# A change to a kernel

A Trainium2 kernel in Tile for eight cores. Each change is traced through the code before it is run; then its result is given, and at the end why.

## The inputs

From the reference program:

~~~python
kernel_name = 'mk_macaron_d1_jaxref_r8_27e66d'
~~~

The reference program's inputs, by name, type and shape, before any split over the cores:

~~~text
L0_attn_x: bfloat16 [8, 256, 256]
L0_attn_w_q: bfloat16 [256, 256]
L0_attn_w_k: bfloat16 [256, 256]
L0_attn_w_v: bfloat16 [256, 256]
L0_attn_w_o: bfloat16 [256, 256]
L0_attn_gate: bfloat16 [1]
L0_attn_memories: bfloat16 [4, 256, 256]
L0_attn_memory_norms: bfloat16 [4, 256]
L0_ffn_w_gate: bfloat16 [256, 64]
L0_ffn_w_shared_up: bfloat16 [256, 128]
L0_ffn_w_shared_down: bfloat16 [64, 256]
L0_ffn_w_up: bfloat16 [64, 256, 64]
L0_ffn_w_down: bfloat16 [64, 32, 256]
~~~

## The kernel

This version passes the check below.

~~~python
import concourse.tile as tile
from concourse import bass, mybir
from concourse.replica_groups import get_cc_xor_peer_info
from contextlib import ExitStack
BF = mybir.dt.bfloat16
F32 = mybir.dt.float32
ACT = mybir.ActivationFunctionType
OP = mybir.AluOpType
AX = mybir.AxisListType
GROUPS = [list(range(8))]
def input_shard_spec():
    return {"L0_attn_x": (("core_a", "core_b", "hbm"), None, None)}
class K:
    def __init__(self, tc, ins, outs):
        self.turn = 0
        self.tc, self.nc, self.outs = tc, tc.nc, outs
        self.ins = {k: v[tuple(slice(None) for _ in v.shape)] for k, v in ins.items()}
    def ps(self, shape, dtype=F32, name="ps", b=None):
        if b is None:
            k, self.turn = self.turn, (self.turn + 1) % 8
        else:
            k = (self.base + b) % 8
        return self.psum.tile(shape, dtype, name=name, tag=f"b{k}")
    def mm(self, out, lhsT, rhs, start, stop=True):
        return self.nc.tensor.matmul(out, lhsT, rhs, start=start, stop=stop, skip_group_check=True)
    def loads(self):
        nc, ins = self.nc, self.ins
        W = self.wp
        self.x0 = W.tile([128, 2, 256], BF, name="x0")
        nc.sync.dma_start(out=self.x0[:], in_=ins["L0_attn_x"].flatten_outer_dims().rearrange("(t p) c -> p t c", p=128))
        self.wg = W.tile([128, 2, 64], BF, name="wg")
        nc.scalar.dma_start(out=self.wg[:], in_=ins["L0_ffn_w_gate"].rearrange("(p j) e -> p j e", j=2))
        self.wut, self.wu, self.wd = [], [], []
        up = ins["L0_ffn_w_up"].rearrange("(a e) (p j) h -> a p e (j h)", a=2, j=4)
        for q in range(8):
            if q % 2 == 0:
                t2 = W.tile([128, 8, 4, 64], BF, name=f"wu{q}")
                for a in range(2):
                    nc.sync.dma_start(out=t2[64 * a:64 * a + 64].rearrange("p e j h -> p e (j h)"), in_=up[a, :, 4 * q:4 * q + 8, :])
            self.wut.append(t2[:, 4 * (q % 2):4 * (q % 2) + 4])
            self.wu.append(W.tile([128, 4, 2, 4, 32], BF, name=f"wr{q}"))
        self.wsu = W.tile([128, 4, 128], BF, name="wsu")
        for a in range(2):
            nc.sync.dma_start(out=self.wsu[64 * a:64 * a + 64], in_=ins["L0_ffn_w_shared_up"].rearrange("(p j) e -> p j e", j=4))
        self.wsd = W.tile([128, 256], BF, name="wsd")
        nc.vector.memset(self.wsd[64:128, :], 0.0)
        nc.sync.dma_start(out=self.wsd[0:64, :], in_=ins["L0_ffn_w_shared_down"])
        down = ins["L0_ffn_w_down"].rearrange("(a q e) h c -> a (e h) q c", a=2, e=4)
        for q in range(2):
            t = W.tile([128, 2, 4, 256], BF, name=f"wd{q}")
            for a in range(2):
                nc.sync.dma_start(out=t[:, a], in_=down[a, :, 4 * q:4 * q + 4, :])
            self.wd.append(t)
        self.wn = {n: W.tile([128, 2, 256], BF, name="n" + n) for n in ("w_q", "w_k", "w_v", "w_o")}
        for n in ("w_q", "w_k", "w_v"):
            self.load_weight(n)
        self.gate = W.tile([128, 1], BF, name="gate")
        nc.sync.dma_start(out=self.gate[:], in_=ins["L0_attn_gate"].unsqueeze(0).to_broadcast([128, 1]))
        self.nrm = W.tile([4, 256], BF, name="nrm")
        nc.sync.dma_start(out=self.nrm[:], in_=ins["L0_attn_memory_norms"])
        self.mem = W.tile([128, 4, 2, 256], BF, name="mem")
    def load_weight(self, n):
        pat = "(p t) c -> p t c" if n == "w_o" else "(t p) c -> p t c"
        self.nc.sync.dma_start(out=self.wn[n][:], in_=self.ins["L0_attn_" + n].rearrange(pat, p=128))
    def load_attention(self):
        self.load_weight("w_o")
        self.nc.sync.dma_start(out=self.mem[:], in_=self.ins["L0_attn_memories"].rearrange("m (t p) e -> p m t e", p=128))
    def relay(self, q):
        eng = self.nc.gpsimd if q in (1, 3, 5, 6, 7) else self.nc.vector
        for v in range(2):
            eng.tensor_copy(out=self.wu[q][:, :, v], in_=self.wut[q][:, :, :, 32 * v:32 * v + 32].rearrange("p e j h -> p j e h"))
    def consts(self):
        nc, C = self.nc, self.cp
        g = nc.gpsimd
        U32 = mybir.dt.uint32
        self.junk = C.tile([128, 512], BF, name="junk")
        nc.vector.memset(self.junk[:].bitcast(U32), 0x3C003C00)
        self.pid = nc.vector.partition_id()
        self.eps = C.tile([128, 1], F32, name="eps")
        nc.vector.memset(self.eps[:], 1e-5)
        self.eps4 = C.tile([128, 1], F32, name="eps4")
        nc.vector.memset(self.eps4[:], 4e-5)
        self.neg1 = C.tile([128, 1], F32, name="neg1")
        nc.vector.memset(self.neg1[:], -1.0)
        one = C.tile([128, 128], F32, name="one")
        g.memset(one[:], 1.0)
        self.ones32 = one
        self.mean32 = C.tile([128, 128], F32, name="mean32")
        nc.vector.memset(self.mean32[:], 1.0 / 256)
        self.id32 = C.tile([128, 128], F32, name="id32")
        g.affine_select(out=self.id32[:], in_=one[:], pattern=[[-1, 128]], compare_op=OP.is_equal, fill=0.0, base=0, channel_multiplier=1)
        tri = C.tile([8, 8], BF, name="tri")
        g.affine_select(out=tri[:], in_=one[0:8, 0:8], pattern=[[1, 8]], compare_op=OP.is_gt, fill=0.0, base=0, channel_multiplier=-1)
        self.id = C.tile([128, 128], BF, name="idb")
        g.tensor_copy(out=self.id[:], in_=self.id32[:])
        self.id2 = C.tile([128, 128], BF, name="id2")
        nc.vector.tensor_scalar_mul(out=self.id2[:], in0=self.id32[:], scalar1=2.0)
        self.um = C.tile([128, 257], BF, name="um")
        g.memset(self.um[:, 128:257], 1.0)
        g.affine_select(out=self.um[:, 0:128], in_=one[:], pattern=[[1, 128]], compare_op=OP.is_gt, fill=0.0, base=0, channel_multiplier=-1)
        self.onesb = self.um[:, 256:257]
        self.tri = tri
        self.wm = C.tile([32, 2, 256], BF, name="wm")
        self.negb = C.tile([128, 128], BF, name="negb")
        nc.vector.memset(self.negb[:], -1.0)
        self.hs = C.tile([128, 256], BF, name="hs")
        nc.vector.memset(self.hs[64:128, :], 0.0)
    def consts2(self):
        nc, C = self.nc, self.cp
        g = nc.gpsimd
        U32 = mybir.dt.uint32
        one = self.ones32
        NEG = -1.0e9
        zero = C.tile([128, 128], BF, name="zero")
        g.memset(zero[:], 0.0)
        self.mqk = C.tile([128, 128], BF, name="mqk")
        self.mkq = C.tile([128, 128], BF, name="mkq")
        g.affine_select(out=self.mqk[:], in_=zero[:], pattern=[[-1, 128]], compare_op=OP.is_ge, fill=NEG, base=0, channel_multiplier=1)
        g.affine_select(out=self.mkq[:], in_=zero[:], pattern=[[1, 128]], compare_op=OP.is_ge, fill=NEG, base=0, channel_multiplier=-1)
        self.aug = C.tile([128, 1], F32, name="aug")
        a4 = C.tile([128, 4], F32, name="a4")
        g.affine_select(out=a4[:], in_=one[:, 0:4], pattern=[[-32, 4]], compare_op=OP.is_equal, fill=0.0, base=-16, channel_multiplier=1)
        self.a4 = a4
        self.wqp = C.tile([128, 2, 16, 32], BF, name="wqp")
        g.memset(self.wqp[:].bitcast(U32), 0)
        self.wkp = C.tile([128, 2, 16, 32], BF, name="wkp")
        g.memset(self.wkp[:].bitcast(U32), 0)
        self.negm = [C.tile([128, n, 4, 32], BF, name=f"negm{k}") for k, n in enumerate((4, 2, 2))]
        for t in self.negm:
            g.memset(t[:].bitcast(U32), 0)
        self.vaug = C.tile([128, 2, 16, 17], BF, name="vaug")
        g.memset(self.vaug[:, :, :, 16], 1.0)
    def bank(self, dtype=F32, name="b", b=None):
        return self.ps([128, 512 if dtype == F32 else 1024], dtype, name=name, b=b)[:]
    def busy(self, p, n):
        for k in range(n):
            self.mm(p, self.id[:], self.junk[:, 0:p.shape[-1]], start=True)
    def warm(self, n):
        p = self.bank(name="wu")
        for k in range(n):
            self.mm(p, self.junk[:, 0:128], self.junk[:], start=(k == 0))
    def attn_weights(self, names, b=None):
        nc, C = self.nc, self.cp
        ps = {}
        for n in names:
            src = self.wn[n]
            q = self.bank(BF, name="wT", b=b)
            p = q[:, 0:512].rearrange("p (j c) -> p j c", j=2)
            for j in range(2):
                for t in range(2):
                    blk = src[:, t, j::2] if n != "w_o" else src[:, t, j * 128:(j + 1) * 128]
                    nc.tensor.transpose(p[:, j, t * 128:(t + 1) * 128], blk, self.id[:])
            if n == "w_v":
                self.nT = C.tile([128, 2, 4], BF, name="nT")
                self.nTs = C.tile([128, 2, 4], BF, name="nTs")
                for t in range(2):
                    nc.tensor.transpose(q[:, 512 + 4 * t:516 + 4 * t], self.nrm[:, t * 128:(t + 1) * 128], self.id[0:4, 0:4])
                norms = q[:, 512:520].rearrange("p (t m) -> p t m", t=2)
            ps[n] = p
        def evacuate():
            for n, p in ps.items():
                if n == "w_q":
                    self.wqT = C.tile([128, 2, 256], BF, name="wqT")
                    nc.scalar.activation(out=self.wqp[:, :, :, 0:16], in_=p.rearrange("p j (h d) -> p j h d", d=16), func=ACT.Copy, scale=0.25)
                    nc.scalar.copy(out=self.wqT[:], in_=p)
                elif n == "w_k":
                    nc.scalar.copy(out=self.wkp[:, :, :, 0:16], in_=p.rearrange("p j (h d) -> p j h d", d=16))
                elif n == "w_v":
                    self.wvT = C.tile([128, 2, 256], BF, name="wvT")
                    nc.scalar.copy(out=self.wvT[:], in_=p)
                    nc.scalar.copy(out=self.nT[:], in_=norms)
                    nc.scalar.activation(out=self.nTs[:], in_=norms, func=ACT.Copy, scale=1.0 / 256)
                else:
                    self.woT = C.tile([128, 2, 256], BF, name="woT")
                    nc.scalar.copy(out=self.woT[:].rearrange("p j (c t) -> p j t c", t=2), in_=p.rearrange("p j (t c) -> p j t c", t=2))
        return evacuate
    def gates(self):
        nc, C = self.nc, self.cp
        self.g = C.tile([128, 2], F32, name="g")
        nc.scalar.activation(out=self.g[:, 0:1], in_=self.gate[:], func=ACT.Exp, scale=-1.0)
        nc.scalar.activation(out=self.g[:, 1:2], in_=self.gate[:], func=ACT.Exp, scale=1.0)
    def finish_gates(self):
        nc = self.nc
        nc.vector.tensor_reduce(out=self.aug[:], in_=self.a4[:], axis=AX.X, op=OP.add)
        nc.vector.tensor_scalar_add(out=self.g[:], in0=self.g[:], scalar1=1.0)
        nc.vector.reciprocal(out=self.g[:], in_=self.g[:])
    def stats(self, x, t):
        nc, S = self.nc, self.sp
        if t == 0:
            self.st = S.tile([128, 2, 6], F32, name="st")
            self.mv = S.tile([128, 2, 2], F32, name="mv")
            self.rs = S.tile([128, 2], F32, name="rs")
        nc.vector.bn_stats(out=self.st[:, t, :], in_=x)
        nc.vector.bn_aggr(out=self.mv[:, t, :], in_=self.st[:, t, :])
    def rstd(self, t, eps=None):
        nc = self.nc
        nc.scalar.activation(out=self.rs[:, t:t + 1], in_=self.mv[:, t, 1:2], func=ACT.Ln, bias=(eps or self.eps)[:])
        nc.scalar.activation(out=self.rs[:, t:t + 1], in_=self.rs[:, t:t + 1], func=ACT.Exp, scale=-0.5)
    def xhat(self, out, x, mv, rs, t):
        self.nc.vector.tensor_scalar(out=out, in0=x, scalar1=mv[:, t, 0:1], scalar2=rs[:, t:t + 1], op0=OP.subtract, op1=OP.mult)
    def raw_transpose(self, x, first):
        nc, S = self.nc, self.sp
        if first:
            p = self.bank(BF, name="xr")
            for t in range(2):
                for j in range(2):
                    nc.tensor.transpose(p[:, 256 * j + 128 * t:256 * j + 128 * t + 128], x[:, t, j::2], self.id[:])
            xr = S.tile([128, 2, 256], BF, name="xr")
            nc.scalar.copy(out=xr[:], in_=p[:, 0:512].rearrange("p (j c) -> p j c", j=2))
            return xr
        xr = S.tile([128, 2, 256], F32, name="xr32")
        ps = [self.bank(name="xr") for t in range(2)]
        for t in range(2):
            for j in range(2):
                nc.tensor.transpose(ps[t][:, 128 * j:128 * j + 128], x[:, t, j::2], self.id32[:])
        for t in range(2):
            nc.scalar.copy(out=xr[:, :, t * 128:(t + 1) * 128], in_=ps[t][:, 0:256].rearrange("p (j c) -> p j c", j=2))
        return xr
    def norm_ffn(self, x):
        nc, S = self.nc, self.sp
        xnb = S.tile([128, 2, 256], BF, name="xnb")
        xT = S.tile([128, 4, 256], BF, name="xT")
        pb = [self.bank(BF, name="xTp") for t in range(2)]
        for t in range(2):
            self.xhat(xnb[:, t], x[t], self.mv, self.rs, t)
            for j in range(4):
                for a in range(2):
                    nc.tensor.transpose(pb[t][64 * a:64 * a + 64, 128 * j:128 * j + 128], xnb[:, t, j::4], self.id[:])
        for t in range(2):
            nc.scalar.copy(out=xT[:, :, t * 128:(t + 1) * 128], in_=pb[t][:, 0:512].rearrange("p (j c) -> p j c", j=4))
        self.hrs = S.tile([128, 2], F32, name="hrs")
        nc.gpsimd.tensor_scalar_mul(out=self.hrs[:], in0=self.rs[:], scalar1=0.5)
        return xT
    def norm_attn(self, acc, x1):
        nc, S = self.nc, self.sp
        xn = [S.tile([128, 256], BF, name=f"xna{t}") for t in range(2)]
        xT = [S.tile([128, 2, 128], BF, name=f"xTa{t}") for t in range(2)]
        def hat(t):
            self.xhat(xn[t][:], acc[t], self.mv, self.rs, t)
        def half(t):
            nc.vector.tensor_scalar_mul(out=x1[:, t, :], in0=acc[t], scalar1=0.5)
        def transpose(t, p=None):
            p = self.bank(BF, name="xTp", b=7) if p is None else p
            for j in range(2):
                nc.tensor.transpose(p[:, 128 * j:128 * j + 128], xn[t][:, j::2], self.id[:])
            nc.scalar.copy(out=xT[t][:], in_=p[:, 0:256].rearrange("p (j c) -> p j c", j=2))
        return hat, half, transpose, xT
    def logits(self, xr, first, between=None):
        nc, S = self.nc, self.sp
        b = self.bank(name="gate")
        lg = b[:, 0:128].rearrange("p (t e) -> p t e", t=2)
        if first:
            self.ncs = self.cp.tile([128, 64], F32, name="ncs")
            for j in range(2):
                self.mm(b[:, 128:192], self.negb[:], self.wg[:, j, :], start=(j == 0))
        for t in range(2):
            for j in range(2):
                self.mm(lg[:, t, :], xr[:, j, t * 128:(t + 1) * 128] if first else xr[t][:, j, :], (self.wg if first else self.wg32)[:, j, :], start=(not first and t == 0 and j == 0))
        xT = between() if between else None
        if first:
            self.relay(0)
            self.relay(1)
            nc.vector.tensor_copy(out=self.ncs[:], in_=b[:, 128:192])
        z = [S.tile([128, 64], F32, name=f"z{t}") for t in range(2)]
        for t in range(2):
            nc.vector.scalar_tensor_tensor(out=z[t][:], in0=self.ncs[:], scalar=self.mv[:, t, 0:1], in1=lg[:, t, :], op0=OP.mult, op1=OP.add)
        return (xT, z) if between else z
    def best(self, z, t):
        nc, S = self.nc, self.sp
        if t == 0:
            self.top = [S.tile([128, 8], F32, name=f"top{k}") for k in range(2)]
            self.mask = [S.tile([128, 64], BF, name=f"mask{k}") for k in range(2)]
        nc.vector.max(out=self.top[t][:], in_=z)
    def chosen(self, z, t):
        self.nc.vector.tensor_scalar(out=self.mask[t][:], in0=z, scalar1=self.top[t][:, 5:6], scalar2=None, op0=OP.is_ge)
    def open_counts(self, li):
        allc = self.sp.tile([8, 64], BF, name=f"allc{li}")
        stack = ExitStack()
        cc = stack.enter_context(self.tc.collective(replica_groups=GROUPS, shared_outs=[allc[:]], sems=1))
        self.counts = (allc, stack, cc)
    def ffn(self, x, z, xT, li, out_dt, tail):
        nc, S = self.nc, self.sp
        first = li == 0
        allc, stack, cc = self.counts
        hrs = self.hrs
        banks = {}
        h = [S.tile([128, 2, 256], BF, name=f"h{kk}") for kk in range(8)]
        def up(kk, t=None):
            if kk not in banks:
                banks[kk] = [self.bank(name=f"up{a}") for a in range(2)]
            ps, wu = banks[kk], self.wu[kk]
            c0, c1 = (0, 256) if t is None else (128 * t, 128 * t + 128)
            for gv in range(2):
                for j in range(4):
                    for a in range(2):
                        r = slice(64 * a, 64 * a + 64)
                        self.mm(ps[a][:, 256 * gv + c0:256 * gv + c1], wu[r, j, gv].rearrange("p e h -> p (e h)"), xT[r, j, c0:c1], start=(gv == 0 and j == 0 and t != 1), stop=(j == 3))
        def silu(kk, direct=False):
            sg = S.tile([128, 2, 256], BF, name="sg", bufs=3)
            for a in range(2):
                nc.scalar.activation(out=sg[:, a], in_=banks[kk][a][:, 0:256], func=ACT.Silu)
                if direct:
                    nc.vector.tensor_mul(out=h[kk][:, a], in0=sg[:, a], in1=banks[kk][a][:, 256:512])
            if direct:
                return
            vb = S.tile([128, 2, 256], BF, name="vb", bufs=3)
            for a in range(2):
                nc.scalar.copy(out=vb[:, a], in_=banks[kk][a][:, 256:512])
            nc.vector.tensor_mul(out=h[kk][:], in0=sg[:], in1=vb[:])
        if not first:
            self.second()
            up(0, 0)
        s = S.tile([128, 2, 64], F32, name="s")
        top, mask = self.top, self.mask
        ws = S.tile([128, 2, 64], F32, name="ws")
        den = S.tile([128, 2], F32, name="den")
        w = S.tile([128, 2, 64], BF, name="w")
        def count():
            cp = self.bank(name="cp")[0:1, 0:64]
            for t in range(2):
                self.mm(cp, self.onesb, mask[t][:], start=(t == 0))
            cnt = S.tile([1, 64], BF, name=f"cnt{li}")
            nc.vector.tensor_copy(out=cnt[:], in_=cp)
            inc = cc.remote_dma_broadcast_einops(allc[:], cnt[:], remote_sem=cc.sems[0], repeat="R p f -> S (R p) f")
            return inc
        if not first:
            inc = count()
            self.keep()
        if first:
            nc.scalar.preload_act_table_set("silu_and_others")
        for t in range(2):
            nc.scalar.activation(out=s[:, t, :], in_=z[t][:], func=ACT.Tanh, scale=hrs[:, t:t + 1])
        up(0, None if first else 1)
        if first:
            inc = count()
        if first:
            self.relay(2)
            self.relay(3)
            self.relay(5)
            self.relay(6)
        up(1)
        for t in range(2):
            nc.vector.scalar_tensor_tensor(out=ws[:, t, :], in0=s[:, t, :], scalar=1.0000001, in1=mask[t][:], op0=OP.add, op1=OP.mult, accum_out=den[:, t:t + 1])
        nc.vector.reciprocal(out=den[:], in_=den[:])
        for t in range(2):
            nc.vector.tensor_scalar_mul(out=w[:, t, :], in0=ws[:, t, :], scalar1=den[:, t:t + 1])
        if first:
            self.relay(4)
        wbs = S.tile([128, 8, 2, 256], BF, name="wbs")
        def capacity():
            cc.wait_inc(cc.sems[0], inc, acquire=[allc[:]])
            stack.close()
            if tail is not None:
                tail(None, None)
            self.mm(self.pp, self.ind[:].to_broadcast([8, 128]), allc[:].unsqueeze(1).to_broadcast([8, 2, 64]), start=False)
            nc.vector.scalar_tensor_tensor(out=w[:], in0=self.pp, scalar=128.0, in1=w[:], op0=OP.is_lt, op1=OP.mult)
        def spread_weights():
            wm = self.wm
            for a in range(2):
                for t in range(2):
                    nc.tensor.transpose(self.pw[0:32, 256 * a + 128 * t:256 * a + 128 * t + 128], w[:, t, 32 * a:32 * a + 32], self.id[:])
            nc.scalar.copy(out=wm[:].rearrange("e a c -> e (a c)"), in_=self.pw[0:32, 0:512])
            for kk in range(8):
                (nc.gpsimd if kk in (1, 4, 7) else nc.sync).dma_start(out=wbs[:, kk].rearrange("p a c -> p (a c)"), in_=wm[4 * kk:4 * kk + 4].rearrange("e a c -> e (a c)").unsqueeze(1).to_broadcast([4, 32, 512]))
            if first:
                self.load_attention()
                self.consts2()
        def position():
            self.pp = self.bank(name="pp")[:, 0:128].rearrange("p (t e) -> p t e", t=2)
            self.pw = self.bank(BF, name="pw")
            self.mm(self.pp[:, 0, :], self.um[:, 0:128], mask[0][:], start=True, stop=False)
            self.mm(self.pp[:, 1, :], self.um[:, 128:256], mask[0][:], start=False, stop=False)
            self.mm(self.pp[:, 1, :], self.um[:, 0:128], mask[1][:], start=False, stop=False)
        if not first:
            position()
            silu(0, True)
            capacity()
        up(2)
        if not first:
            spread_weights()
        if first:
            silu(0, True)
        if first:
            position()
        silu(1, True)
        up(3)
        if first:
            self.relay(7)
            self.wg32 = self.cp.tile([128, 2, 64], F32, name="wg32")
            nc.gpsimd.tensor_copy(out=self.wg32[:], in_=self.wg[:])
            self.ind = self.cp.tile([8, 1], BF, name="ind")
            nc.vector.tensor_copy(out=self.ind[:], in_=self.tri[:, bass.ds(self.pid, 1)])
        silu(2, True)
        if first:
            capacity()
        up(4)
        if first:
            spread_weights()
        def weigh(kk):
            (nc.gpsimd if not first and kk in (0, 2, 4) else nc.vector).tensor_mul(out=h[kk][:], in0=h[kk][:], in1=wbs[:, kk])
        silu(3, True)
        up(5)
        silu(4, True)
        up(6)
        weigh(0)
        silu(5, True)
        up(7)
        weigh(1)
        silu(6)
        weigh(2)
        self.base = self.turn
        sh = [self.bank(name=f"sh{a}") for a in range(2)]
        for j in range(4):
            for a in range(2):
                r = slice(64 * a, 64 * a + 64)
                self.mm(sh[a][0:64, 0:256], self.wsu[r, j, 64 * a:64 * a + 64], xT[r, j, :], start=(j == 0), stop=(j == 3))
        weigh(3)
        silu(7)
        if first:
            evacuate = self.attn_weights(["w_k", "w_q", "w_v"])
        acc = [self.bank(name=f"acc{t}")[:, 0:256] for t in range(2)]
        sgs = S.tile([64, 256], BF, name="sgs")
        nc.scalar.activation(out=sgs[:], in_=sh[1][0:64, 0:256], func=ACT.Silu)
        nc.scalar.preload_act_table_set("natural_log_exp_and_others")
        if first:
            self.gates()
            evacuate()
        for kk in (4, 5, 6):
            weigh(kk)
        nc.vector.tensor_mul(out=self.hs[0:64, :], in0=sgs[:], in1=sh[0][0:64, 0:256])
        weigh(7)
        if first:
            for t in range(2):
                self.mm(acc[t], self.id2[:], x[:, t, :], start=True, stop=False)
        def down(kk, t):
            for m in range(2):
                self.mm(acc[t], h[kk][:, m, t * 128:(t + 1) * 128], self.wd[kk // 4][:, m, kk % 4, :], start=(not first and kk == 0 and m == 0), stop=(kk == 7 and m == 1))
        y = S.tile([128, 2, 256], out_dt, name=f"y{li}")
        if not first:
            for kk in range(6):
                down(kk, 0)
            for kk in range(3):
                down(kk, 1)
        for t in range(2):
            for kk in range(0 if first else (6, 3)[t], 8):
                down(kk, t)
                if kk == 6:
                    self.mm(acc[t], self.hs[:, t * 128:(t + 1) * 128], self.wsd[:], start=False, stop=False)
                if t == 1 and kk == 6 and first:
                    norm[2](0)
            if first:
                if t == 0:
                    pre = [self.ps([128, 4, 128], name="sc", b=k) for k in (0, 1, 4)]
                    blocks = self.mqk[:].unsqueeze(1).to_broadcast([128, 4, 128])
                    nc.vector.tensor_copy(out=pre[0][:], in_=blocks)
                if t == 1:
                    self.attn_weights(["w_o"], 5)()
                self.stats(acc[t], t)
                self.rstd(t, self.eps4)
                if t == 0:
                    self.finish_gates()
                    norm = self.norm_attn(acc, y)
                    norm[0](0)
                    norm[1](0)
                    for p in pre[1:]:
                        nc.scalar.copy(out=p[:], in_=blocks)
            else:
                nc.vector.scalar_tensor_tensor(out=y[:, t, :], in0=acc[t], scalar=0.5, in1=x[:, t, :], op0=OP.mult, op1=OP.add)
                tail(y, t)
        if first:
            return self.attention(norm, y, pre)
        return acc, y
    def attention(self, norm, x1, pre):
        nc, S = self.nc, self.sp
        hat, half, transpose, xT = norm
        ROWS = [slice(32 * j, 32 * j + 32) for j in range(4)]
        B2, B3, B4, B5, B6, B0, B1, B7 = range(8)
        q = [S.tile([128, 4, 128], BF, name=f"q{t}") for t in range(2)]
        k = [S.tile([128, 4, 128], BF, name=f"k{t}") for t in range(2)]
        qa = [S.tile([128, n, 128], BF, name=f"qa{c}") for c, n in enumerate((4, 2, 2))]
        pr = [[S.tile([128, 4, 128], BF, name=f"pr{c}{j}") for j in range(4)] for c in range(3)]
        loc = [S.tile([128, 16, 16], BF, name=f"loc{t}") for t in range(2)]
        sb, eb = {}, {}
        def project(w, t, b):
            p = self.ps([128, 4, 128], name="pj", b=b)
            for i in range(4):
                for j in range(2):
                    self.mm(p[:, i, :], w[:, j, 4 * i:4 * i + 4, :].rearrange("p a b -> p (a b)"), xT[t][:, j, :], start=(i == 0 and j == 0))
            return p
        def take(o, p, vector=False):
            if vector:
                nc.vector.tensor_scalar_add(out=o, in0=p, scalar1=self.aug[:])
            else:
                nc.scalar.activation(out=o, in_=p, func=ACT.Identity, bias=self.aug[:])
        def mask(into, c, j, b, m):
            p = self.ps([128, 4, 128], name="sc", b=b)
            into[c, j] = p
            o = p[:] if c == 0 else p[:, 1::2, :]
            n = 4 if c == 0 else 2
            self.mm(o, self.id[:], m[:].unsqueeze(1).to_broadcast([128, n, 128]), start=True, stop=False)
        def s_score(c, js):
            if c == 0:
                for i in range(4):
                    for j in js:
                        r = ROWS[j]
                        self.mm(sb[c, j][:, i, :], q[0][r, i, :], k[0][r, i, :], start=False)
                return
            for i in range(2):
                for kt in range(2):
                    for j in js:
                        r, e = ROWS[j], 2 * (c - 1) + i
                        self.mm(sb[c, j][:, 2 * i + kt, :], q[1][r, e, :], k[kt][r, e, :], start=False)
        def rowmax(c, js):
            for j in js:
                p = sb[c, j][:] if c == 0 else sb[c, j][:].rearrange("p (i a) b -> p i (a b)", i=2)
                nc.vector.tensor_reduce(out=self.negm[c][:, :, j, 16], in_=p, axis=AX.X, op=OP.max, negate=True)
        def fold(c, b):
            n = 4 if c == 0 else 2
            shared = not isinstance(b, int)
            p = b if shared else self.ps([128, n, 128], name="qa", b=b)
            self.mm(p[:, 0:n, :], self.id[:], q[0][:] if c == 0 else q[1][:, 2 * c - 2:2 * c, :], start=True, stop=False)
            for i in range(n):
                self.mm(p[:, i, :], self.negm[c][:, i].rearrange("p a b -> p (a b)"), self.id[:], start=False)
            return lambda: nc.scalar.copy(out=qa[c][:], in_=p[:, 0:n, :])
        def e_score(c, js, banks=None):
            if banks:
                for j, b in zip(js, banks):
                    eb[c, j] = self.ps([128, 4, 128], name="sc", b=b)
            for i in range(4 if c == 0 else 2):
                for kt in range(1 if c == 0 else 2):
                    for j in js:
                        r = ROWS[j]
                        self.mm(eb[c, j][:, i if c == 0 else 2 * i + kt, :], k[kt][r, i if c == 0 else 2 * (c - 1) + i, :], qa[c][r, i, :], start=(c < 2 and i == 0 and kt == 0))
        def exps(c, js):
            for j in js:
                nc.scalar.activation(out=pr[c][j][:], in_=eb[c, j][:], func=ACT.Exp)
        def affine(c):
            for j in range(4):
                blk = pr[c][j][:] if c == 0 else pr[c][j][:, 1::2, :]
                nc.gpsimd.affine_select(out=blk, in_=blk, pattern=[[0, 4 if c == 0 else 2], [1, 128]], compare_op=OP.is_ge, fill=0.0, base=0, channel_multiplier=-1)
        def values(c, av, start, js=range(4)):
            n = 4 if c == 0 else 2
            for j in js:
                for i in range(n):
                    h = 4 * (i if c == 0 else 2 * (c - 1) + i) + j
                    for kt in range(1 if c == 0 else 2):
                        self.mm(av[:, h, :], pr[c][j][:, i if c == 0 else 2 * i + kt, :], self.vaug[:, kt, h, :], start=(start and j == 0 and i == 0 and kt == 0))
        def divide(t, av, hs):
            rs = S.tile([128, 16], F32, name=f"rsum{t}")
            n = hs.stop - hs.start
            nc.vector.reciprocal(out=rs[:, hs], in_=av[:, hs, 16])
            nc.vector.tensor_mul(out=loc[t][:, hs, :], in0=av[:, hs, 0:16], in1=rs[:, hs].unsqueeze(2).to_broadcast([128, n, 16]))
        for j in range(3):
            sb[0, j] = pre[j]
        pk = project(self.wkp, 0, B5)
        take(k[0][:], pk[:], True)
        pq = project(self.wqp, 0, B4)
        hat(1)
        take(q[0][:], pq[:])
        half(1)
        mask(sb, 0, 3, B0, self.mqk)
        vp = self.ps([128, 2, 256], name="vpp", b=B5)
        def v_project(t):
            for j in range(2):
                self.mm(vp[:, t, :], xT[t][:, j, :], self.wvT[:, j, :], start=(t == 0 and j == 0))
        xhl = [[S.tile([128, 256], BF, name=f"xhl{t}{k}") for k in range(2)] for t in range(2)]
        xr = [S.tile([128, 2, 2, 128], BF, name=f"xr{t}") for t in range(2)]
        def parts(t):
            nc.gpsimd.tensor_copy(out=xhl[t][0][:], in_=x1[:, t, :])
            nc.gpsimd.tensor_sub(out=xhl[t][1][:], in0=x1[:, t, :], in1=xhl[t][0][:])
        def turn(t, p):
            for m in range(2):
                for j in range(2):
                    nc.tensor.transpose(p[:, m, j, :], xhl[t][m][:, j::2], self.id[:])
        for t in range(2):
            parts(t)
        both = self.bank(BF, name="both", b=B7)
        xp = both[:, 256:768].rearrange("p (m j c) -> p m j c", m=2, j=2)
        turn(0, xp)
        v_project(0)
        transpose(1, both)
        nc.scalar.copy(out=xr[0][:], in_=xp)
        qf = self.ps([128, 2, 256], name="qf", b=B1)
        nc.vector.memset(qf[:], 1.0)
        s_score(0, range(4))
        pk = project(self.wkp, 1, B4)
        take(k[1][:], pk[:])
        pq = project(self.wqp, 1, B7)
        take(q[1][:], pq[:])
        rowmax(0, range(4))
        for t in range(2):
            for m in range(2):
                for j in range(2):
                    self.mm(qf[:, m, t * 128:(t + 1) * 128], self.wqT[:, j, m * 128:(m + 1) * 128], xT[t][:, j, :], start=False)
        sig = S.tile([128, 2, 256], BF, name="sig")
        sums = S.tile([128, 2], F32, name="sums")
        em = S.tile([128, 2, 256], F32, name="em")
        nc.scalar.activation(out=em[:], in_=qf[:], func=ACT.Exp, bias=self.neg1[:])
        for d in range(2):
            nc.vector.scalar_tensor_tensor(out=sig[:, d, :], in0=em[:, d, :], scalar=1.0, in1=qf[:, d, :], op0=OP.min, op1=OP.max, accum_out=sums[:, d:d + 1])
        shl = [S.tile([128, 2], BF, name=f"shl{m}") for m in range(2)]
        nc.gpsimd.tensor_copy(out=shl[0][:], in_=sums[:])
        nc.gpsimd.tensor_sub(out=shl[1][:], in0=sums[:], in1=shl[0][:])
        v_project(1)
        nc.scalar.activation(out=self.vaug[:, :, :, 0:16], in_=vp[:].rearrange("p t (h d) -> p t h d", d=16), func=ACT.Copy, scale=self.g[:, 1:2])
        SB = [B4, B2, B3, B7]
        for j in range(4):
            mask(sb, 1, j, SB[j], self.mqk)
        s_score(1, range(4))
        fold(0, B6)()
        rowmax(1, [0, 1])
        rec = S.tile([128, 8], F32, name="rec")
        mx = S.tile([128, 1], F32, name="mx")
        we = S.tile([128, 4], F32, name="we")
        wsum = S.tile([128, 1], F32, name="wsum")
        coef = S.tile([128, 2, 4], BF, name="coef")
        wogs = [S.tile([128, 2, 64], BF, name=f"wog{m}") for m in range(2)]
        p = self.ps([128, 4, 128], name="sc", b=B0)
        eb[0, 2] = p
        self.busy(p[:].rearrange("p a b -> p (a b)"), 2)
        for j, b in ((0, B6), (1, B1), (3, B5)):
            eb[0, j] = self.ps([128, 4, 128], name="sc", b=b)
        e_score(0, range(4))
        rp = self.bank(name="rp", b=B4)
        rl = rp[:, 64:68]
        for t in range(2):
            for d in range(2):
                self.mm(rp[:, 4 * t:4 * t + 4], sig[:, d, t * 128:(t + 1) * 128], self.nT[:, d, :], start=(t == 0 and d == 0))
        for m in range(2):
            for d in range(2):
                self.mm(rl, shl[m][:, d:d + 1].to_broadcast([128, 128]), self.nTs[:, d, :], start=False)
        exps(0, [0, 1])
        rowmax(1, [2])
        nc.vector.tensor_reduce(out=mx[:], in_=rl, axis=AX.X, op=OP.max, negate=True)
        nc.vector.tensor_scalar_max(out=rec[:], in0=rp[:, 0:8], scalar1=1e-6)
        exps(0, [2])
        nc.scalar.activation(out=we[:], in_=rl, func=ACT.Exp, bias=mx[:], accum_out=wsum[:])
        rowmax(1, [3])
        SB = [B2, B3, B4, B7]
        p = self.ps([128, 4, 128], name="sc", b=B2)
        sb[2, 0] = p
        self.busy(p[:].rearrange("p a b -> p (a b)"), 1)
        self.mm(p[:, 1::2, :], self.id[:], self.mqk[:].unsqueeze(1).to_broadcast([128, 2, 128]), start=True, stop=False)
        mask(sb, 2, 1, B3, self.mqk)
        s_score(2, (0, 1))
        fold(1, B6)()
        exps(0, [3])
        affine(0)
        for j in (2, 3):
            mask(sb, 2, j, SB[j], self.mqk)
        s_score(2, (2, 3))
        rowmax(2, [0])
        nc.vector.reciprocal(out=rec[:], in_=rec[:])
        nc.vector.reciprocal(out=wsum[:], in_=wsum[:])
        rowmax(2, [1])
        nc.vector.tensor_scalar(out=we[:], in0=we[:], scalar1=wsum[:], scalar2=self.g[:, 0:1], op0=OP.mult, op1=OP.mult)
        rowmax(2, [2])
        nc.vector.tensor_mul(out=coef[:], in0=rec[:].rearrange("p (t m) -> p t m", t=2), in1=we[:].unsqueeze(1).to_broadcast([128, 2, 4]))
        rowmax(2, [3])
        EB = [B1, B0, B6, B5]
        e_score(1, (0, 1), EB[0:2])
        e_score(1, (2, 3), EB[2:4])
        exps(1, range(4))
        affine(1)
        self.open_counts(1)
        self.every = [S.tile([128, 7, 256], BF, name=f"every{t}") for t in range(2)]
        for e in self.every:
            nc.gpsimd.memset(e[:].bitcast(mybir.dt.uint32), 0)
        av0f = self.bank(name="av0", b=B2)
        av0 = av0f[:, 0:272].rearrange("p (h d) -> p h d", d=17)
        values(0, av0, True)
        wog = av0f[:, 384:512].rearrange("p (d e) -> p d e", d=2)
        for d in range(2):
            for t in range(2):
                self.mm(wog[:, d, :], self.wn["w_o"][:, t, d * 128:(d + 1) * 128], self.wg[:, t, :], start=False)
        cpn = []
        for t in range(2):
            p = self.ps([128, 4, 128], name="cpn", b=(B3, B4)[t])
            for m in range(4):
                self.mm(p[:, m, :], coef[:, t, m:m + 1].to_broadcast([128, 128]), self.id[:], start=(m == 0))
            cpn.append(p)
        fold(2, B7)()
        for j in range(4):
            mask(eb, 2, j, EB[j], self.mkq)
        e_score(2, range(4))
        cb = [S.tile([128, 4, 128], BF, name=f"cb{t}") for t in range(2)]
        sgc = [S.tile([128, 2, 4, 128], BF, name=f"sgc{t}") for t in range(2)]
        nc.vector.tensor_copy(out=cb[0][:], in_=cpn[0][:])
        nc.scalar.copy(out=cb[1][:], in_=cpn[1][:])
        exps(2, range(4))
        av1f = self.bank(name="av1", b=B3)
        av1 = av1f[:, 0:272].rearrange("p (h d) -> p h d", d=17)
        comb = [self.ps([128, 2, 128], name=f"comb{t}", b=(B7, EB[0])[t]) for t in range(2)]
        cT = [S.tile([128, 2, 128], BF, name=f"cT{t}") for t in range(2)]
        ops = [self.bank(name="op", b=(B4, EB[2])[t]) for t in range(2)]
        def spread(t):
            for d in range(2):
                nc.vector.tensor_mul(out=sgc[t][:, d], in0=cb[t][:], in1=sig[:, d:d + 1, t * 128:(t + 1) * 128].to_broadcast([128, 4, 128]))
        def residual(t):
            nc.scalar.copy(out=ops[t][:, 0:256], in_=x1[:, t, :])
        def memory(t, dts=range(2)):
            for dt in dts:
                for m in range(4):
                    for d in range(2):
                        self.mm(comb[t][:, dt, :], self.mem[:, m, d, dt * 128:(dt + 1) * 128], sgc[t][:, d, m, :], start=(dt == 0 and m == 0 and d == 0), stop=False)
        def locT(t, dt):
            self.mm(comb[t][:, dt, :], loc[t][:, 8 * dt:8 * dt + 8, :].rearrange("p a b -> p (a b)"), self.id[:], start=False)
        def plain_logits(t):
            for m in range(2):
                for j in range(2):
                    self.mm(lg[t], xr[t][:, m, j, :], self.wg[:, j, :], start=(m == 0 and j == 0), stop=False)
        def output(t):
            for dt in range(2):
                self.mm(ops[t][:, 0:256], cT[t][:, dt, :], self.woT[:, dt, :], start=False, stop=(dt == 1))
        def output_logits(t):
            for m in range(2):
                for dt in range(2):
                    self.mm(lg[t], cT[t][:, dt, :], wogs[m][:, dt, :], start=False)
        spread(0)
        divide(0, av0, slice(0, 16))
        spread(1)
        residual(0)
        residual(1)
        memory(0)
        values(1, av1, True)
        locT(0, 0)
        locT(0, 1)
        nc.vector.tensor_copy(out=wogs[0][:], in_=wog)
        divide(1, av1, slice(0, 8))
        nc.vector.tensor_copy(out=cT[0][:], in_=comb[0][:])
        memory(1, (0,))
        values(2, av1, False)
        divide(1, av1, slice(8, 16))
        nc.vector.tensor_sub(out=wogs[1][:], in0=wog, in1=wogs[0][:])
        memory(1, (1,))
        output(0)
        locT(1, 0)
        locT(1, 1)
        nc.scalar.copy(out=cT[1][:], in_=comb[1][:])
        lg = [self.bank(name="lg", b=b)[:, 0:64] for b in (EB[1], B7)]
        z = [S.tile([128, 64], F32, name=f"z{t}") for t in range(2)]
        def gate(t):
            nc.vector.scalar_tensor_tensor(out=z[t][:], in0=self.ncs[:], scalar=self.mv[:, t, 0:1], in1=lg[t], op0=OP.mult, op1=OP.add)
            self.best(z[t][:], t)
        self.stats(ops[0][:, 0:256], 0)
        self.rstd(0)
        plain_logits(0)
        output_logits(0)
        gate(0)
        output(1)
        xp = self.bank(BF, name="xp", b=B2)[:, 0:512].rearrange("p (m j c) -> p m j c", m=2, j=2)
        turn(1, xp)
        nc.scalar.copy(out=xr[1][:], in_=xp)
        idle = self.bank(name="idle", b=B3)
        xn = [S.tile([128, 256], BF, name=f"xnb{t}") for t in range(2)]
        xT = S.tile([128, 4, 256], BF, name="xT")
        x2 = S.tile([128, 2, 256], F32, name="x2")
        self.hrs = S.tile([128, 2], F32, name="hrs")
        def hat2(t):
            self.xhat(xn[t][:], ops[t][:, 0:256], self.mv, self.rs, t)
        def norm(t, copy):
            p = self.bank(BF, name="xTp", b=(B3, EB[3])[t])
            for j in range(4):
                for a in range(2):
                    nc.tensor.transpose(p[64 * a:64 * a + 64, 128 * j:128 * j + 128], xn[t][:, j::4], self.id[:])
            copy(out=xT[:, :, t * 128:(t + 1) * 128], in_=p[:, 0:512].rearrange("p (j c) -> p j c", j=4))
        self.stats(ops[1][:, 0:256], 1)
        self.rstd(1)
        nc.scalar.preload_act_table_set("silu_and_others")
        self.chosen(z[0][:], 0)
        hat2(0)
        hat2(1)
        self.busy(idle, 2)
        plain_logits(1)
        output_logits(1)
        norm(0, nc.vector.tensor_copy)
        def second():
            norm(1, nc.scalar.copy)
            gate(1)
            self.chosen(z[1][:], 1)
            nc.gpsimd.tensor_scalar_mul(out=self.hrs[:], in0=self.rs[:], scalar1=0.5)
        self.second = second
        def keep():
            for t in range(2):
                nc.vector.tensor_copy(out=x2[:, t, :], in_=ops[t][:, 0:256])
        self.keep = keep
        self.turn = (self.base + B1) % 8
        return x2, xT, z
    def tail(self, y, t):
        nc = self.nc
        if y is None:
            self.tail_stack = ExitStack()
            self.cc = self.tail_stack.enter_context(self.tc.collective(replica_groups=GROUPS, shared_outs=[e[:] for e in self.every], sems=2))
            return
        every, cc = self.every[t], self.cc
        def peer(arm, core, bit):
            return get_cc_xor_peer_info(core, bit, node_id_4=arm.node_id_4)
        for arm in self.tc.SwitchCoreId([mybir.EngineType.Pool], n=128):
            rank = arm.logical % 8
            if rank:
                p = peer(arm, arm.logical, rank)
                cc.remote_dma(every[:, rank - 1, :], y[:, t, :], remote_sem=cc.sems[t], pid=p.peer_pid, routing_id=p.peer_routing_id, dma_engine_mask=p.peer_dma_mask)
            else:
                if t == 0:
                    cc.wait_entry_barrier(synchronizes=[every[:]])
                total = sum(bin(peer(arm, arm.logical + r, r).peer_dma_mask).count("1") for r in range(1, 8))
                cc.wait_inc(cc.sems[t], total, acquire=[every[:]])
        out = self.outs[0][:, :, :].rearrange("r (t p) c -> p r t c", p=128)
        nc.sync.dma_start(out=out[:, 0, t, :], in_=y[:, t, :])
        nc.scalar.dma_start(out=out[:, 1:5, t, :], in_=every[:, 0:4, :])
        nc.sync.dma_start(out=out[:, 5:8, t, :], in_=every[:, 4:7, :])
        if t == 1:
            self.tail_stack.close()
    def body(self):
        nc = self.nc
        nc.scalar.preload_act_table_set("natural_log_exp_and_others")
        self.open_counts(0)
        self.loads()
        self.consts()
        with self.tc.psum_pool(name="ps", bufs=1) as self.psum:
            self.warm(4)
            for t in range(2):
                self.stats(self.x0[:, t, :], t)
                self.rstd(t)
            xr = self.raw_transpose(self.x0, True)
            self.warm(2)
            xT = self.norm_ffn([self.x0[:, t, :] for t in range(2)])
            z = self.logits(xr, True)
            for t in range(2):
                self.best(z[t][:], t)
            for t in range(2):
                self.chosen(z[t][:], t)
            x2, xT, z = self.ffn(self.x0, z, xT, 0, F32, None)
            self.ffn(x2, z, xT, 1, BF, self.tail)
    def run(self):
        tc, nc = self.tc, self.nc
        with tc.sbuf_pool(name="w", bufs=1) as self.wp, tc.sbuf_pool(name="c", bufs=1) as self.cp, \
                tc.sbuf_pool(name="s", bufs=1) as self.sp:
            with tc.manual_schedule():
                self.body()
def kernel(tc, ins, outs):
    K(tc, ins, outs).run()
~~~

## The check

Each version is built for the chip and then run in the instruction-level simulator with its race detector on. The run must end, and the outputs must be finite and agree with the reference within bounds. A version can fail by a data race, a semaphore race, a deadlock, NaN or inf, wrong values, a read of memory that it has not written, or a refusal by the build. The simulator fills memory that was never written with NaN and refuses most reads of bytes that still belong to an earlier tile. Tile gives a tile its slot at its first write; tiles of one tag take their slots in the order in which the code first writes them, while other ready work may be reordered; a deadlock over slots is found when the kernel is built.

## Change 1, to the kernel above

~~~diff
--- before.py
+++ after.py
@@ -316,7 +316,8 @@
         den = S.tile([128, 2], F32, name="den")
         w = S.tile([128, 2, 64], BF, name="w")
         def count():
-            cp = self.bank(name="cp")[0:1, 0:64]
+            self.cpp = self.bank(name="cpp")
+            cp = self.cpp[0:1, 384:448]
             for t in range(2):
                 self.mm(cp, self.onesb, mask[t][:], start=(t == 0))
             cnt = S.tile([1, 64], BF, name=f"cnt{li}")
@@ -344,8 +345,6 @@
         nc.vector.reciprocal(out=den[:], in_=den[:])
         for t in range(2):
             nc.vector.tensor_scalar_mul(out=w[:, t, :], in0=ws[:, t, :], scalar1=den[:, t:t + 1])
-        if first:
-            self.relay(4)
         wbs = S.tile([128, 8, 2, 256], BF, name="wbs")
         def capacity():
             cc.wait_inc(cc.sems[0], inc, acquire=[allc[:]])
@@ -359,15 +358,15 @@
             for a in range(2):
                 for t in range(2):
                     nc.tensor.transpose(self.pw[0:32, 256 * a + 128 * t:256 * a + 128 * t + 128], w[:, t, 32 * a:32 * a + 32], self.id[:])
-            nc.scalar.copy(out=wm[:].rearrange("e a c -> e (a c)"), in_=self.pw[0:32, 0:512])
+            nc.vector.tensor_copy(out=wm[:].rearrange("e a c -> e (a c)"), in_=self.pw[0:32, 0:512])
             for kk in range(8):
                 (nc.gpsimd if kk in (1, 4, 7) else nc.sync).dma_start(out=wbs[:, kk].rearrange("p a c -> p (a c)"), in_=wm[4 * kk:4 * kk + 4].rearrange("e a c -> e (a c)").unsqueeze(1).to_broadcast([4, 32, 512]))
             if first:
                 self.load_attention()
                 self.consts2()
         def position():
-            self.pp = self.bank(name="pp")[:, 0:128].rearrange("p (t e) -> p t e", t=2)
-            self.pw = self.bank(BF, name="pw")
+            self.pp = self.cpp[:, 0:128].rearrange("p (t e) -> p t e", t=2)
+            self.pw = self.cpp[:, 128:384].bitcast(BF)
             self.mm(self.pp[:, 0, :], self.um[:, 0:128], mask[0][:], start=True, stop=False)
             self.mm(self.pp[:, 1, :], self.um[:, 128:256], mask[0][:], start=False, stop=False)
             self.mm(self.pp[:, 1, :], self.um[:, 0:128], mask[1][:], start=False, stop=False)
@@ -376,13 +375,13 @@
             silu(0, True)
             capacity()
         up(2)
+        if first:
+            silu(0, True)
+            position()
+            self.relay(4)
+        silu(1, True)
         if not first:
             spread_weights()
-        if first:
-            silu(0, True)
-        if first:
-            position()
-        silu(1, True)
         up(3)
         if first:
             self.relay(7)
@@ -394,10 +393,10 @@
         if first:
             capacity()
         up(4)
-        if first:
-            spread_weights()
         def weigh(kk):
             (nc.gpsimd if not first and kk in (0, 2, 4) else nc.vector).tensor_mul(out=h[kk][:], in0=h[kk][:], in1=wbs[:, kk])
+        if first:
+            spread_weights()
         silu(3, True)
         up(5)
         silu(4, True)
@@ -439,10 +438,9 @@
         if not first:
             for kk in range(6):
                 down(kk, 0)
-            for kk in range(3):
-                down(kk, 1)
-        for t in range(2):
-            for kk in range(0 if first else (6, 3)[t], 8):
+            down(0, 1)
+        for t in range(2):
+            for kk in range(0 if first else (6, 1)[t], 8):
                 down(kk, t)
                 if kk == 6:
                     self.mm(acc[t], self.hs[:, t * 128:(t + 1) * 128], self.wsd[:], start=False, stop=False)
~~~

### Trace

1. The hunks in order.
   - `count()`: the tile `cp` becomes `self.cpp = self.bank(name="cpp")`, a whole fp32 bank, and the count goes to `[0:1, 384:448]`.
   - `self.relay(4)` leaves its place before `wbs` (it writes `wu[4]` from `wut[4]`).
   - `spread_weights`: the copy PSUM to `wm` goes from ScalarE to VectorE.
   - `position()`: `pp` becomes columns 0:128 of `cpp`, and `pw` becomes columns 128:384 viewed as bf16. Two calls to `self.bank` disappear.
   - After `up(2)`: the first layer runs `silu(0, True)`, `position()`, `relay(4)`; then `silu(1, True)` for both layers; then the second layer's `spread_weights()`.
   - Around `up(4)`: the first layer's `spread_weights()` now stands after the `weigh` definition, still after `up(4)`.
   - Down loops: the second layer does `down(0, 1)` early instead of three, and the main loop for t=1 starts at 1 instead of 3.

2. Shapes of the shared bank. `bank()` returns a [128, 512] fp32 access pattern, 2 KiB per partition. `pp` takes columns 0:128, `pw` takes 128:384 (256 words = 512 bf16), and the count takes 384:448. The three are disjoint. The transposes write `256 * a + 128 * t` up to 512 bf16 on partitions 0:32, exactly the range that `self.pw[0:32, 0:512]` reads. `w` and `self.id` are BF, and so is the view. Runs are of even length and start on word boundaries, which is the form the Trainium skill's PSUM page gives as landing each element at its own address.

3. Do the accumulation bits survive sharing? The count uses `start=(t == 0)` with one output partition, so it clears quadrant 0 and then sums both masks. `position()` begins with `start=True` on `pp[:, 0, :]` over 128 partitions, which clears the bits of the whole bank, not its data. `pp[:, 1, :]` then overwrites on its first write, and its second write adds. In both layers the count's matmuls precede `position()`, so no count sum is open then. `capacity()` adds `self.ind` times `allc` with `start=False`, and all `pp` bits are set by then. A bf16 transpose clears the bank's bits, but the transposes read `w`, which is rewritten by the instruction that reads `self.pp`; no matmul adds into `pp` afterwards. The values are right.

4. Could VectorE reading the count collide with TensorE writing `pp` in the same bank? `nc.vector.tensor_copy(out=cnt[:], in_=cp)` and the first `pp` matmul now touch one tile. The dependency tracking serializes two engines on one bank within a tensor, so the accesses are ordered at some cost in time. No conflict.

5. Operands of the changed copy: VectorE reads bf16 PSUM and writes bf16 SBUF `wm`, with a single PSUM input. That is legal. The DMAs read `wm` after it through tracked accesses.

6. `relay(4)` moved: who reads `wu[4]`? Only `up(4)`. In the first layer `relay(4)` is written after `position()`, ahead of `up(3)` and `up(4)`. VectorE does it, since 4 is not in `(1, 3, 5, 6, 7)`. The second layer reads the same `wu[4]`. Closed.

7. Down loops. t=0 runs kk 0..5, then 6..7. t=1 runs kk 0, then 1..7. Each kk is summed once, and the start falls on kk=0, m=0. The weighed `h[0]` exists by then. Closed.

8. Now the bank rotation. `ps` without `b` takes `k = self.turn` and advances modulo 8, and the pool has `bufs=1`, so each tag `b{k}` has one slot. Two calls fewer shift every later bank. The first layer starts at turn 0: `warm(4)` b0, `raw_transpose` b1, `warm(2)` b2, `norm_ffn` b3 and b4, `logits` b5. In `ffn`: `up(0, None)` takes b6 and b7, and `count()` then takes `cpp` = b0.
   - `up(1)`: b1, b2.
   - `up(2)`: b3, b4. `position()` takes none.
   - `up(3)`: b5, b6 (b6 belonged to `up(0)` a=0, read by `silu(0, True)` before).
   - `up(4)`: b7, b0.

   Before the change `pp` and `pw` took b5 and b6, `up(3)` b7 and b0, and `up(4)` b1 and b2.

9. Is `cpp` finished when `up(4)` wants b0? The printed order of the first layer is `silu(2, True)`, `capacity()`, `up(4)`, then `spread_weights()`. `capacity()` reads `pp`, but `spread_weights()` still transposes into `self.pw` and copies from it, both in the `cpp` tile on b0. So the last accessors of `cpp` come after `up(4)` in the code.

10. What `up(4)` does with b0: `banks[kk] = [self.bank(name=f"up{a}") for a in range(2)]` makes the a=1 tile on tag b0. Its first write is the second matmul, `gv=0, j=0, a=1`. That write needs the slot, which is free only when `cpp` is released, and the release depends on all accessors of `cpp`: the four transposes and the VectorE copy to `wm`. The transposes sit on TensorE after the 16 matmuls of `up(4)`.

11. Can the order be changed to escape? The transposes depend only on `w` and the already placed `cpp`, so a scheduler free to lift ready work could run them ahead of `up(4)`. But the body runs under `with tc.manual_schedule():`, whose name and the hand-interleaved code indicate that the written order is kept. Then TensorE waits at `up(4)` for a release that only a later TensorE instruction can bring. The definition of `manual_schedule` is not printed; that is the remaining uncertainty.

12. Second layer for comparison. `self.turn = (self.base + B1) % 8` with B1 = 6 starts at base+6: `up(0, 0)` takes +6 and +7, `cpp` +0, `up(1)` +1 and +2, `up(2)` +3 and +4. `spread_weights()` then runs before `up(3)` (+5, +6) and `up(4)` (+7, +0). Here `cpp` is finished before its bank is asked for. Only the first layer has the cycle.

13. Could the slot be taken over silently instead, giving a stale read or wrong values? A slot is given at the first write and only when the earlier tile is released, so the new tile waits rather than overwriting. That leaves a cycle, which is found at build.

14. Weighing. Sharing, bits, types, relay order and the down split all close. The one fault is `up(4)` a=1 asking for b0 while `cpp` still has the transposes of `spread_weights()` ahead of it in the first layer. The forecast is a deadlock over the PSUM slot of tag b0, met at build before any value is computed.

Verdict before the run: it deadlocks (chance of passing: 9 in 100).

### Result

The version deadlocked.

~~~text
concourse.bass_interp.DeadlockException: Deadlock detected!
Tile up1_405 (needed by I-407, InstMatmult from kernel.py::25) is waiting for a slot of tag 'b0' of pool 'ps' (bufs=1); all of that tag's slots are held by cpp_301.
If the tiles on a line above must be live at the same time, raise bufs= for their tag or give some of them another tag.
Core 0, ins I-408, InstMatmult from kernel.py::25 deadlocked waiting for instruction I-407, InstMatmult from kernel.py::25 to start in instruction I-408
Core 0, ins I-409, InstMatmult from kernel.py::25 deadlocked waiting for instruction I-408, InstMatmult from kernel.py::25 to start in instruction I-409
~~~

## Trying a fix

Step 10 found it: `up1_405` is the a=1 tile of the first layer's `up(4)`, first written by I-407, and `cpp_301` holds `b0` for transposes written later. Those must come first; sharing one bank can stay, so the first layer's `spread_weights()` moves ahead of `up(4)`.

~~~diff
--- before.py
+++ after.py
@@ -393,9 +393,8 @@
         if first:
             capacity()
+            spread_weights()
         up(4)
         def weigh(kk):
             (nc.gpsimd if not first and kk in (0, 2, 4) else nc.vector).tensor_mul(out=h[kk][:], in0=h[kk][:], in1=wbs[:, kk])
-        if first:
-            spread_weights()
         silu(3, True)
         up(5)
~~~

The transposes and the copy to `wm` now precede `up(4)`, so `cpp` can release `b0`. Recounted, later first-layer pairs take b1/b2, b3/b4 and b5/b6 after their earlier readers; base is 7, and attention's relative banks are unchanged. The second layer already spreads before asking for its shared bank again. The remaining risk is a fault hidden in the bf16 view of the shared fp32 bank or in its written-bits. Chance of passing: 88 in 100.

The patched version passed the check.

The run confirms that the patch cures the fault: the cycle is gone and the shared bank stays (the patched version was not run on a chip). In the first layer it gives up the place of `up(4)` between `capacity()` and the transposes, where TensorE could run it while VectorE did the last scaling of `w`; the a=1 matmuls of `up(4)` now also wait for the copy to `wm`. "Those must come first" is too strong: by the printed order, tag `b3` or `b4` for the a=1 tile of `up(4)` would also do, with the rest of the rotation kept, though no run tried it. `silu(2, True)` has read the earlier tiles there, and `up(6)`, which asks for those tags next, stands after `silu(4, True)`. Not every other tag would serve: `b5` and `b6` are held until `silu(3, True)`, and `b7` has the a=0 tile. No run tested any hunk alone.

## Why change 1 failed

The rule that decides the case, with TensorE's written order kept under `manual_schedule`, is in the check: a tile gets its slot at its first write, and the first writes of one tag keep the written order. A one-slot tag therefore needs every use of the earlier tile to be able to finish before the next tile's first write.

Before the change, `pp` and `pw` had b5 and b6 and `up(4)` had b1 and b2, so `up(4)` could stand ahead of the transposes.

On a chip. The build stops while the instructions are being ordered, so no program exists and nothing reaches a chip.

The trace in hindsight. The forecast was right. Steps 8 to 10 decided it, and their rotation recounts.

Step 11 is false in "depend only on `w` and the already placed `cpp`": the transposes also read `self.id[:]`. Step 10 lists the four transposes and the copy as "all accessors"; `cpp` also has the count and `pp` accesses, which are written earlier. Neither changes the cycle.

Step 11 rested on the unprinted `manual_schedule`; the deadlock settles that the transposes were not lifted ahead. The passing run of the patched version agrees with the closures on bits, relay order and the down split, which it keeps, though it tested none of them alone.

To carry over. When a change alters how many tiles are taken from a rotating set of one-slot tags, or how long one of them lives, recount the rotation. For each tile, where another tile's first write on its tag stands between its own first write and its last access, check that this access can still finish before that write.
